# A change to a kernel

A Trainium2 kernel in raw Bass. Each change is traced through the code before it is run; then its result is given, and at the end why.

## The inputs

From the reference program:

~~~python
kernel_name = 'mk_xattn_ffn_d2_seqx_r4_8f49d8'
~~~

The reference program's inputs, by name, type and shape:

~~~text
x: float32 [8, 256, 256]
ctx_768: float32 [8, 256, 192]
mask_BxS_bf1: bool [8, 256]
mask_BxS2_bf1: bool [8, 256]
L0_xattn_Wq: float32 [256, 128]
L0_xattn_Wk: float32 [192, 128]
L0_xattn_Wv: float32 [192, 256]
L0_xattn_W_film_in: float32 [256, 512]
L0_xattn_b_film_in: float32 [512]
L0_xattn_W_film_out: float32 [256, 512]
L0_xattn_b_film_out: float32 [512]
L0_xattn_g_norm_in: float32 [256]
L0_xattn_b_norm_in: float32 [256]
L0_xattn_g_norm_out: float32 [256]
L0_xattn_b_norm_out: float32 [256]
L0_xattn_g_ffn: float32 [256]
L0_xattn_b_ffn: float32 [256]
L0_xattn_W1: float32 [256, 1024]
L0_xattn_b1: float32 [1024]
L0_xattn_W2: float32 [1024, 256]
L0_xattn_b2: float32 [256]
L0_xattn_log_dt: float32 [256]
L0_xattn_A_re: float32 [256, 64]
L0_xattn_A_im: float32 [256, 64]
L0_xattn_C_re: float32 [256, 64]
L0_xattn_C_im: float32 [256, 64]
L0_xattn_D_skip: float32 [256]
L0_xattn_mod_gate: float32 []
L0_ffn_q_nw: float32 [255, 256]
L0_ffn_q_nb: float32 [255]
L0_ffn_q_w1: float32 [256, 256, 16]
L0_ffn_q_b1: float32 [256, 16]
L0_ffn_q_w2: float32 [256, 16, 256]
L0_ffn_q_b2: float32 [256, 256]
L0_ffn_k_nw: float32 [255, 256]
L0_ffn_k_nb: float32 [255]
L0_ffn_k_w1: float32 [256, 256, 16]
L0_ffn_k_b1: float32 [256, 16]
L0_ffn_k_w2: float32 [256, 16, 256]
L0_ffn_k_b2: float32 [256, 256]
L0_ffn_v_nw: float32 [255, 256]
L0_ffn_v_nb: float32 [255]
L0_ffn_v_w1: float32 [256, 256, 16]
L0_ffn_v_b1: float32 [256, 16]
L0_ffn_v_w2: float32 [256, 16, 256]
L0_ffn_v_b2: float32 [256, 256]
L0_ffn_f_nw: float32 [255, 256]
L0_ffn_f_nb: float32 [255]
L0_ffn_f_w1: float32 [256, 256, 16]
L0_ffn_f_b1: float32 [256, 16]
L0_ffn_f_w2: float32 [256, 16, 256]
L0_ffn_f_b2: float32 [256, 256]
L1_xattn_wq: float32 [256, 256]
L1_xattn_bq: float32 [256]
L1_xattn_wk: float32 [192, 256]
L1_xattn_bk: float32 [256]
L1_xattn_wv: float32 [192, 256]
L1_xattn_bv: float32 [256]
L1_xattn_wo: float32 [256, 256]
L1_xattn_bo: float32 [256]
L1_ffn_router_w: float32 [256, 8]
L1_ffn_router_bias: float32 []
L1_ffn_gate_w: float32 [8, 256, 128]
L1_ffn_up_w: float32 [8, 256, 128]
L1_ffn_down_w: float32 [8, 128, 256]
L1_ffn_s_gate_w: float32 [256, 512]
L1_ffn_s_up_w: float32 [256, 512]
L1_ffn_s_down_w: float32 [512, 256]
~~~

## The kernel

This version passes the check below. Parts that the changes do not touch are left out, as marked.

~~~python
from contextlib import ExitStack
import numpy as np
import concourse.bass as bass
from concourse import mybir
ALU = mybir.AluOpType
ACT = mybir.ActivationFunctionType
AX_X = mybir.AxisListType.X
F32 = mybir.dt.float32
BF16 = mybir.dt.bfloat16
I32 = mybir.dt.int32
U8 = mybir.dt.uint8
P = 128
B = 8
S = 256
D = 256
DCTX = 192
CP = DCTX // 2
ST = S // P
DC = D // P
NT = B * ST
H0, DH0, TOPK = 4, 32, 32
# ... lines 22 to 50 left out
def reached(eng, signal, i, k=None):
    eng.wait_ge(signal.s, i * signal.per + (signal.per if k is None else k))
def reached_apart(eng, signal, i, k=None):
    wait_apart(eng, signal.s, i * signal.per + (signal.per if k is None else k))
def released(eng, signal, i):
    eng.wait_ge(signal.s, i * signal.per)
def wait_apart(eng, handle, value):
    eng.to_reg(value)
    eng.wait_ge(handle, 1)
    eng.wait_ge(handle, value)
# ... lines 61 to 71 left out
class Chain:
    def __init__(self, eng, handle, turn=0, per=0):
        self.eng, self.s, self.base, self.per, self.n = eng, handle, turn * per, per, 0
    def mark(self, ins):
        self.n += 1
        ins.then_inc(self.s, 1)
        return self.n
    def wait(self, n=None):
        self.eng.wait_ge(self.s, self.base + (self.n if n is None else n))
    def __call__(self, ins):
        self.mark(ins)
        self.wait()
    def wait_apart(self):
        wait_apart(self.eng, self.s, self.base + self.n)
    def end(self):
        assert self.n == self.per, f"the turn has {self.n} steps"
class Core:
    def __init__(self, nc, ctx, dram):
# ... lines 90 to 94 left out
        self.minus_half = self.sb(ctx, "minus_half", [P, ST])
        self.plus_half = self.sb(ctx, "plus_half", [P, ST])
        self.loads = [self.sem("x_loaded"), self.sem("ctx_loaded")]
        self.setup = self.sem("constants_set")
# ... lines 99 to 104 left out
    def sb(self, ctx, name, shape, dt=F32, side="left"):
        return ctx.enter_context(self.nc.sbuf_tensor(name, shape, dt, side=side))
# ... lines 107 to 123 left out
    def sem(self, name):
        handle = self.nc.alloc_semaphore(name=name)
        self.own.append(handle)
        return handle
# ... lines 128 to 134 left out
    def flag(self, name, per=1):
        return Signal(self.sem(name), per)
def row(ap):
    return ap.rearrange("(a n) -> a n", a=1)
def rstd_of(pool, steps, out, var, minus_half):
    steps(pool.tensor_scalar(out, var, EPS, None, ALU.add))
    return pool.tensor_tensor(out, out, minus_half, ALU.pow)
PARTS = 2 * 32 + 1
UNIT = CP
class FirstWeights:
    LOADS, LATE = 16, 6
    def __init__(self, core, ctx):
        self.dram = core.dram
        def sb(name, shape, dt=F32):
            return core.sb(ctx, "a_" + name, shape, dt)
# ... lines 150 to 153 left out
        bias = sb("biases", [UNIT + 1, 4 * D])
# ... lines 155 to 197 left out
def first_stage(core, ctx, kr, ki, weights, leaves, tokens):
    nc, dram = core.nc, core.dram
    R = H0 * ST
    HALF = R // 2
    HD = D // 2
    with ExitStack() as own:
        def sb(name, shape, dt=F32):
            return core.sb(own, name, shape, dt)
# ... lines 206 to 213 left out
        dcr, dci, etop = shared("s4_dC_a_etop", [[HD], [HD]], [[R, TOPK]])
# ... lines 215 to 228 left out
                        [ST, D], [ST, D], [ST, D], [ST, D], [DC, S], [ST, D], [ST, D]])
        xt = [xt0, xt1]
# ... lines 231 to 241 stand in the diff
        v = [sb(f"a_v{n}", [P, ST, 2 * CP]) for n in range(2)] + [v2]
        xnT, qk, score = sb("a_xnT", [P, DC, S]), sb("a_qk", [P, 2, S]), sb("a_score", [P, R, S])
        top = sb("a_top", [P, R, TOPK])
        nmax, einv = sb("a_nmax", [P, R]), sb("a_einv", [P, R])
# ... lines 246 to 248 left out
        log_in, fields, kdft_in, x_first = (core.sem("s4_" + n) for n in (
            "log_dt_in", "fields_in", "kernel_dft_in", "x_first_in"))
        chain, tables_built, picked = (core.sem("s4_" + n) for n in ("steps", "leaf_tables", "picks"))
        asked, given, g_blank, khalf = (core.sem("s4_" + n) for n in (
            "act_asked", "act_given", "G_blank", "K_half"))
        tables, kdone, kevac, fdone, spectrum_in = (core.sem("s4_" + n) for n in (
            "tables", "k", "k_evac", "f", "spectrum_in"))
        film_set, last_biased = core.sem("a_film_set"), core.sem("a_last_biased")
        turned_ps, turned_sb, folded_ps, folded = (core.sem("a_" + n) for n in (
            "wv_turned_ps", "wv_turned", "film_folded_ps", "film_folded"))
        keys_ps, keys_sb = core.flag("a_keys_ps"), core.flag("a_keys")
# ... lines 260 to 266 stand in the diff
        score_ps, score_sb = sig("a_score_ps"), sig("a_score_sb")
        first8, left, taken = sig("a_max"), sig("a_left"), sig("a_taken")
        exps, ranked, etop_sb = sig("a_exps"), sig("a_ranked"), sig("a_etop")
        shares, scaled, mean_sb = sig("a_shares"), sig("a_scaled", 2), sig("a_mean")
        at_ps, at_sb = sig("a_attnT_ps"), sig("a_attnT_sb")
        ct_ps, ct_sb = sig("a_ctT_ps"), sig("a_ctT_sb")
        fin_ps, fout_ps, fout_sb = sig("a_film_in_ps"), sig("a_film_out_ps", ST), sig("a_film_out", ST)
        x1_sb, spec_ps, spec_sb = sig("a_x1"), sig("a_spec_ps"), sig("a_spec")
        y_sb, y_ps, xt_pre, xt_sb = sig("a_y"), sig("a_y_ps"), sig("a_xt_pre"), sig("a_xt")
        h_var, h_rs, h_sb = sig("a_h_var"), sig("a_h_rstd"), sig("a_h")
        hT_ps, hT_sb = sig("a_hT_ps"), sig("a_hT_sb")
        up_ps, up_sb = sig("a_up_ps", HC), sig("a_up", HC)
        dn_ps, dn_sb = sig("a_down_ps"), sig("a_down")
        o_var, o_rs, o_sb, done = sig("a_o_var"), sig("a_o_rstd"), sig("a_o"), sig("a_done")
# ... lines 281 to 286 stand in the diff
            d = slice(n * HD // 2, (n + 1) * HD // 2)
            return (ksb[NA * q:NA * (q + 1)].rearrange("a (h d) c -> a h d c", h=2)[:, :, d],
                    pk[:, d, :, 2 * q:2 * q + 2].rearrange("a d h c -> a h d c"))
        with nc.Block() as block:
            @block.sync
            def _(sp):
# ... lines 293 to 300 left out
                sp.dma_start(core.x[:, 0:ST], x_in[:, 0:ST]).then_inc(x_first, 16)
                sp.dma_start(core.x[:, ST:], x_in[:, ST:]).then_inc(core.loads[0], 16)
                for c in range(2):
                    sp.dma_start(core.ctxT[:, c, :].rearrange("p (b s) -> p b s", b=B),
                                 dram["ctxT"][:, c * CP:(c + 1) * CP, :].rearrange("b p s -> p b s")
                                 ).then_inc(core.loads[1], 16)
                weights.load(sp)
                sp.dma_start(kdft[:], dram["kernel_dft"]).then_inc(kdft_in, 16)
            @block.gpsimd
# ... lines 310 to 330 stand in the diff
                    do.mark(pool.tensor_tensor(film_t[:], w_s, b_in[:].unsqueeze(1).to_broadcast(
                        [P, DC, D]), ALU.mult))
                    do(pool.tensor_tensor(w_s, w_s, g_in[:].unsqueeze(1).to_broadcast([P, DC, D]),
# ... lines 334 to 338 left out
                    do.wait()
# ... lines 340 to 351 left out
                def bias_remainders():
# ... lines 353 to 356 left out
                    pool.tensor_tensor(down_bias[64:65], down_bias[64:65], parts[64:65],
                                       ALU.subtract).then_inc(bias_rest, 1)
# ... lines 359 to 364 left out
                def step(i):
# ... lines 366 to 369 left out
                    if has(z):
                        x_z = core.x[:, z * ST:(z + 1) * ST, :]
                        biased = pool.tensor_tensor(x_z, x_z, b_out[:].unsqueeze(1)
                                                    .to_broadcast(wide), ALU.add)
                        if z < B - 1:
# ... lines 375 to 382 stand in the diff
                            return
                        reached(pool, o_sb, z)
# ... lines 385 to 394 stand in the diff
                                           xn[m % SLOTS][:], ALU.add).then_inc(xt_pre.s, 1)
                        reached(pool, spec_sb, m)
# ... lines 397 to 403 left out
                        released(pool, y_ps, m)
                        do.mark(pool.tensor_tensor(yspec[:, 0, :], prod[:, 0, :], prod[:, 1, :],
                                                   ALU.subtract))
# ... lines 407 to 412 stand in the diff
                pool.memset(core.plus_half[:], 0.5).then_inc(core.setup, 1)
                pool.wait_ge(core.setup, 4)
# ... lines 415 to 419 left out
                do(pool.memset(half[:], -0.5))
                do(pool.memset(neg_mask[:], NEG_MASK))
                do(pool.memset(pick[:], 0.0))
# ... lines 423 to 430 stand in the diff
                film_gains()
                bias_remainders()
                add_skip()
                step(-1)
                leaves.build(pool, Chain(pool, tables_built))
# ... lines 436 to 438 left out
            def _(act):
                def bias_first():
                    act.activation(parts[:], down_bias[:], ACT.Copy).then_inc(bias_cast, 1)
                def bias_second():
                    act.wait_ge(bias_rest, 1)
                    for r in (slice(32, 64), slice(64, 65)):
                        act.activation(parts[r], down_bias[r], ACT.Copy).then_inc(bias_cast, 1)
                def bias_third():
                    act.wait_ge(bias_rest, 2)
                    act.activation(parts[64:65], down_bias[64:65], ACT.Copy).then_inc(bias_cast, 1)
                def film_folded():
                    act.wait_ge(turned_ps, 1)
                    act.activation(wvT[:], pC[:, :, 0:2 * CP], ACT.Copy).then_inc(turned_sb, 1)
                    for n in range(2):
                        act.wait_ge(folded_ps, n + 1)
                        act.activation(film[n][0:CP], pW[0:CP, 2 * n:2 * n + 2].rearrange(
                            "p c k s -> p c (k s)"), ACT.Copy).then_inc(folded, 1)
                        unit = slice(UNIT, UNIT + 1)
# ... lines 457 to 467 stand in the diff
                        reached(act, xT_ps, f - SLOTS)
                    for t in range(ST):
                        n = f * ST + t
                        last = act.activation(xn[f % SLOTS][:, t, :], core.x[:, n, :], ACT.Identity,
                                              bias=x_off[:, n:n + 1], scale=x_r1[:, n:n + 1])
                    last.then_inc(xn_sb.s, 1)
                def gelus(e, chunks):
                    released(act, dn_ps, e)
                    for c in chunks:
                        reached(act, up_ps, e, c // 2 * 2 + 2)
                        act.activation(act1[:, c, :], pW[:, 2 + c // 2 % 2, c % 2, :], ACT.Gelu,
                                       bias=b1[:, c:c + 1]).then_inc(up_sb.s, 1)
                def values_out(f):
                    reached(act, v_ps, f)
                    act.activation(v[f % SLOTS][:], pB[:, :, 0:2 * CP], ACT.Copy).then_inc(v_sb.s, 1)
                def exponents(b):
                    reached(act, first8, b)
                    released(act, mean_sb, b)
                    for j in range(R):
                        last = act.activation(prob[:, j, :], score[:, j, :], ACT.Exp,
                                              bias=nmax[:, j:j + 1], scale=scale)
                    last.then_inc(exps.s, 1)
                def projected(f):
                    reached(act, xT_ps, f)
                    act.activation(xnT[:], pA[:], ACT.Copy).then_inc(xT_sb.s, 1)
                    reached(act, proj_ps, f)
                    released(act, score_ps, f)
                    own = slice(0, 2 if f < 2 else 1)
# ... lines 496 to 503 stand in the diff
                    for n in range(2):
                        for j in range(n * HALF, (n + 1) * HALF):
                            last = act.activation(prob[:, j, :], prob[:, j, :], ACT.Copy,
                                                  scale=einv[:, j:j + 1])
                        last.then_inc(scaled.s, 1)
                def scores_out(f):
# ... lines 510 to 512 left out
                    act.activation(score[:].rearrange("p (h t) s -> p h t s", h=H0), pW[:],
                                   ACT.Copy).then_inc(score_sb.s, 1)
                def kernel_out(n):
                    act.wait_ge(kdone, n + 1)
                    for q in range(4):
                        act.activation(*k_part(n, q), ACT.Copy).then_inc(khalf, 1)
                def step(i):
                    m, b, f, e, z = i, i + 1, i + 2, i - 1, i - 2
                    if has(m):
                        reached(act, at_ps, m)
                        act.activation(attnT[:], pW[:, 2], ACT.Copy).then_inc(at_sb.s, 1)
                    if has(f):
                        values_out(f)
                    if has(m):
                        reached(act, ct_ps, m)
                        act.activation(ctT[0:CP], pC[0:CP], ACT.Copy).then_inc(ct_sb.s, 1)
                    if has(e):
                        reached(act, h_rs, e)
                        released(act, hT_ps, e)
                        for t in range(ST):
                            last = act.activation(h[:, t, :], xt[e % 2][:, t, :], ACT.Identity,
                                                  bias=off[:, 0, t:t + 1], scale=rstd[:, 0, t:t + 1])
                        last.then_inc(h_sb.s, 1)
                    if has(z):
                        reached(act, o_rs, z)
                        released(act, done, z)
                        for t in range(ST):
                            last = act.activation(out[:, t, :], xr[:, t, :], ACT.Identity,
                                                  bias=off[:, 1, t:t + 1], scale=rstd[:, 1, t:t + 1])
                        last.then_inc(o_sb.s, 1)
                    if has(e):
                        reached(act, hT_ps, e)
                        released(act, up_ps, e)
                        for c in range(DC):
                            last = act.activation(hT[:, c, :], pA[:, c, :], ACT.Identity,
                                                  bias=b_ffn[:, c:c + 1], scale=g_ffn[:, c:c + 1])
# ... lines 549 to 553 left out
                    if has(m):
                        released(act, xt_sb, m)
                        for t in range(ST):
                            reached(act, fout_ps, m, t + 1)
                            act.activation(f_out[:, t, :], (pB, pC)[t][:].rearrange(
                                "p a s -> p (a s)"), ACT.Copy).then_inc(fout_sb.s, 1)
                    if has(e):
                        gelus(e, range(HC // 2))
                    if has(m):
                        reached(act, spec_ps, m)
                        released(act, y_sb, m)
                        act.activation(spec[:], pW[:, 0:2].rearrange("p c k d -> p c (k d)"),
                                       ACT.Copy).then_inc(spec_sb.s, 1)
# ... lines 567 to 575 left out
                act.wait_ge(asked, 1)
                act.activation(em1[:], tmp[6][:], ACT.Tanh, scale=0.5).then_inc(given, 1)
# ... lines 578 to 600 stand in the diff
                bias_second()
                top_exponents(0)
# ... lines 603 to 607 left out
                for t, ps in ((kr, pC), (ki, pH)):
                    act.activation(t[:], ps[:], ACT.Copy).then_inc(spectrum_in, 1)
# ... lines 610 to 615 left out
            def _(dve):
                do = Chain(dve, chain)
                def stats(buffer, mean_var, tiles, src, signal):
                    for t in tiles:
                        do.mark(dve.bn_stats(buffer[:, t, :], src(t)))
                    do.wait_apart()
                    for t in tiles:
                        last = dve.bn_aggr(mean_var[:, t, :], buffer[:, t, :])
                    last.then_inc(signal.s, 1)
                def row_in(r, j):
                    return score[:, j, :] if r == 0 else rest[:, j, :]
                def eight(b, r):
                    if r == 0:
                        reached_apart(dve, score_sb, b)
                        released(dve, exps, b)
                    elif r == 1:
                        reached_apart(dve, left, b)
# ... lines 633 to 639 stand in the diff
                                          ).then_inc(first8.s, 1)
                def take(r, rows, signal=None):
                    do.wait_apart()
                    for j in rows:
                        last = dve.match_replace(rest[:, j, :], top[:, j, 8 * r:8 * r + 8],
                                                 row_in(r, j), NEG_TAKEN)
# ... lines 646 to 656 left out
                def pairs_of(b):
# ... lines 658 to 663 left out
                    released(dve, at_ps, b)
                    dve.tensor_tensor(pair[:], prob[:, 0:HALF], prob[:, HALF:R], ALU.add
                                      ).then_inc(mean_sb.s, 1)
# ... lines 667 to 673 stand in the diff
                        released(dve, h_sb, e - 1 if e else 0)
                        x_e = xt[e % 2]
# ... lines 676 to 678 left out
                        reached_apart(dve, xt_sb, e)
# ... lines 680 to 688 left out
                    if z == B - 1:
# ... lines 690 to 694 left out
                        dve.tensor_tensor(x_z, x_z, out[:], ALU.add).then_inc(done.s, 1)
# ... lines 696 to 698 left out
                    if has(m):
                        reached(dve, fin_ps, m)
                        reached(dve, xn_sb, m)
                        released(dve, spec_ps, m)
# ... lines 703 to 705 left out
                                x1[:, t, :], xn[m % SLOTS][:, t, :], x_r2[:, n:n + 1],
                                pW[:, t, 0, :], ALU.mult, ALU.mult))
# ... lines 708 to 742 stand in the diff
                    do(dve.tensor_scalar(n, c, LOG2E, ROUND, ALU.mult, ALU.add))
                    do(dve.tensor_scalar(n, n, ROUND, None, ALU.subtract))
# ... lines 745 to 760 left out
                def csquare(outr, outi, ar, ai, t0, t1):
# ... lines 762 to 764 left out
                    do.wait()
# ... lines 766 to 771 left out
                dve.tensor_tensor(b, dt[:], aim[:], ALU.mult).then_inc(asked, 1)
                dve.wait_ge(asked, 1)
# ... lines 774 to 777 left out
                do(dve.tensor_scalar(n, n, ROUND, None, ALU.subtract))
                do(dve.scalar_tensor_tensor(r, n, -PI2_A, b, ALU.mult, ALU.add))
# ... lines 780 to 787 stand in the diff
                do(dve.tensor_tensor(sq_, s_quart[:], s_quart[:], ALU.mult))
                do(dve.tensor_scalar(sh, sq_, -2.0, 1.0, ALU.mult, ALU.add))
# ... lines 790 to 804 left out
                do(dve.tensor_tensor(sq_, er, aim[:], ALU.mult))
                do(dve.tensor_tensor(ei, ei, sq_, ALU.subtract))
# ... lines 807 to 813 stand in the diff
                         tr[:, 0:have, d], ti[:, 0:have, d],
                         br[:, d].unsqueeze(1).to_broadcast(wide),
                         bi[:, d].unsqueeze(1).to_broadcast(wide),
# ... lines 817 to 835 left out
                def products():
# ... lines 837 to 839 left out
                    for out, a, b, op in ((gr, cr, nci, ALU.add), (gi, nci, cr, ALU.subtract)):
                        do.mark(dve.tensor_tensor(t0, zr[:], a, ALU.mult))
                        do.mark(dve.tensor_tensor(t1, zi[:], b, ALU.mult))
                        do.wait()
# ... lines 844 to 846 left out
                        do.wait()
# ... lines 848 to 851 left out
                do(dve.tensor_copy(cosb, zr[:, 1, :]))
                do(dve.tensor_copy(sinb, zi[:, 1, :]))
# ... lines 854 to 861 stand in the diff
                r16, i16 = sq[cur][:, 0, :], sq[cur][:, 1, :]
                csquare(r16, i16, r8, i8, sh, sq_)
                for n in range(2):
                    d = slice(n * HD // 2, (n + 1) * HD // 2)
# ... lines 866 to 872 left out
            def _(pe):
# ... lines 874 to 1095 left out
                pe.wait_ge(core.loads[1], 32)
# ... lines 1097 to 1107 left out
                pe.wait_ge(khalf, 8)
                scores(1)
# ... lines 1110 to 1124 stand in the diff
    def __init__(self, core, ctx):
        self.mv = core.sb(ctx, "token_mean_var", [P, NT, 2])
        self.factor = core.sb(ctx, "token_factor", [P, NT])
class Norms:
    def __init__(self, core, ctx, name, kinds, tiles=ST, lasting=False):
        self.core, self.kinds, self.tiles = core, kinds, tiles
        self.st = core.sb(ctx, name + "_stats", [P, tiles, 6])
        self.mv = core.sb(ctx, name + "_mean_var", [P, kinds, tiles, 2])
        self.rstd = core.sb(ctx, name + "_rstd", [P, kinds, tiles])
        self.half = core.sb(ctx, name + "_minus_half", [P, tiles])
        sem = core.lasting_sem if lasting else core.sem
        self.var = Signal(sem(name + "_var"), kinds)
        self.rs = Signal(sem(name + "_rs"), kinds)
    def stats(self, dve, do, n, src):
        for t in range(self.tiles):
            do.mark(dve.bn_stats(self.st[:, t, :], src(t)))
        do.wait_apart()
        for t in range(self.tiles):
            last = dve.bn_aggr(self.mv[:, n, t, :], self.st[:, t, :])
        last.then_inc(self.var.s, 1)
# ... lines 1145 to 1203 left out
        do(pool.affine_select(out=self.tri[:], in_=self.tri[:], compare_op=ALU.is_gt, fill=0.0,
                              base=0, pattern=[[1, P]], channel_multiplier=-1))
# ... lines 1206 to 1210 left out
        do(pool.affine_select(out=here, in_=here, compare_op=ALU.is_ge, fill=0.0, base=0,
                              pattern=[[-WORD, WORDS]], channel_multiplier=1))
        do(pool.affine_select(out=here, in_=here, compare_op=ALU.is_ge, fill=0.0, base=WORD - 1,
                              pattern=[[WORD, WORDS]], channel_multiplier=-1))
# ... lines 1215 to 1244 left out
        self.loads = 0
# ... lines 1246 to 1264 left out
class Routing:
    NF = 3
    ITEMS = B + 2 * B
    def __init__(self, core, ctx, tokens, leaves, places, rows, nw, xnT, banks, spaces):
        self.core, self.tokens, self.leaves = core, tokens, leaves
        self.places, self.rows, self.nw, self.xnT = places, rows, nw, xnT
        def sb(n, shape, dt=F32):
            return core.sb(ctx, "r_" + n, shape, dt)
        self.nb = sb("nb", [P, self.NF, 2])
        self.st, self.hold = sb("stats", [P, NT - NEXT * ST, 6]), sb("hold", [P, ST])
# ... lines 1275 to 1280 left out
        self.loaded = [core.sem(f"r_loaded{f}") for f in range(self.NF)]
        (self.ready, self.var, self.rs, self.norm, self.T_ps, self.T_sb, self.L_ps, self.side_sb,
         self.S_ps, self.leaf_sb, self.G_ps, self.G_sb, self.routed, self.rows_out) = (
            core.sem("r_" + n) for n in ("ready", "var", "factor_out", "norm", "T_ps", "T_sb", "L_ps",
# ... lines 1285 to 1301 left out
    def pool(self, pool):
        do = Chain(pool, self.core.sem("r_pool"))
        for b in range(NEXT, B):
            q = slice(b * ST, (b + 1) * ST)
            wait_apart(pool, self.var, b - NEXT + 1)
            standard_factors(self.core, pool, do, self.tokens.factor[:, q], self.hold[:],
                             self.tokens.mv[:, q, 1]).then_inc(self.rs, 1)
            pool.wait_ge(self.rs, b - NEXT + 1)
    def act_turned(self, act, b):
        act.wait_ge(self.T_ps, b + 1)
        act.activation(self.xnT[:, b], self.psT, ACT.Copy).then_inc(self.T_sb, 1)
# ... lines 1313 to 1324 left out
    def dve_first(self, dve, do):
        self.dve_normal(dve, 0)
        self.dve_normal(dve, 1)
        mv = self.tokens.mv
# ... lines 1329 to 1331 left out
        for t in range(NEXT * ST, NT):
            last = dve.bn_aggr(mv[:, t, :], self.st[:, t - NEXT * ST, :])
            if t % ST == ST - 1:
                last.then_inc(self.var, 1)
        self.leaves.convert(dve, do)
        do(dve.memset(self.places.earlier[:, :, 0, :], 0.0))
    def dve_normal(self, dve, b):
        if b >= NEXT:
            dve.wait_ge(self.var, b - NEXT + 1)
            dve.wait_ge(self.rs, b - NEXT + 1)
# ... lines 1342 to 1362 left out
    def dve_take(self, dve, do, n):
# ... lines 1364 to 1369 left out
        for t in range(b * ST, (b + 1) * ST):
            do.wait()
# ... lines 1372 to 1420 left out
        self.core, self.leaf_i, self.weights = core, leaf_i, weights
# ... lines 1422 to 1434 left out
class Rests:
    def __init__(self, core, ctx, name):
        self.line = core.sb(ctx, name + "_rest", [1, 64], I32)
        self.over = core.sem(name + "_rested")
# ... lines 1439 to 1448 left out
        self.core = core
# ... lines 1450 to 1465 left out
def group_products(core, name, first, nf, leaves, weights, places, rows, beside, gelu=False,
                   tokens=None, ahead=None):
# ... lines 1468 to 1470 left out
    with ExitStack() as own:
        def sb(n, shape, dt=F32):
            return core.sb(own, f"{name}_{n}", shape, dt)
# ... lines 1474 to 1485 left out
        numbered, found_ps, found_in, column_in = (core.sem(f"{name}_{n}") for n in (
# ... lines 1487 to 1501 left out
        counted, count_in, ranked, steps_at, words_ps, words_in = (
            core.sem(f"{name}_{n}") for n in ("counted", "count_in", "ranked", "steps_at", "words_ps",
                                              "words_in"))
        slots_in, chain = core.sem(name + "_slots_in"), core.sem(name + "_steps")
        tile_in = [core.sem(f"{name}_tile_in{n}") for n in range(RING)]
        seeded = [core.sem(f"{name}_seeded{t}") for t in range(NT)]
        stored = [[core.sem(f"{name}_stored{n}_{t}") for t in range(NT)] for n in range(min(nf, 2))]
        x_ps, x_sb, w_sb, h_ps, h_act, h_sb, y_ps, y_sb, blank = (
            core.sem(f"{name}_{n}") for n in ("x_ps", "x_sb", "w_sb", "h_ps", "h_act", "h_sb",
# ... lines 1511 to 1543 left out
        with nc.Block() as block:
# ... lines 1545 to 1637 left out
            def _(act):
# ... lines 1639 to 1656 left out
                def activate(f, u, g):
# ... lines 1658 to 1661 left out
                    act.activation(act_h[n % 2][:], psH[n % 2][:, 0:P],
                                   ACT.Gelu if gelu else ACT.Relu,
                                   bias=weights.b1[:, first + f, bass.ds(g, 1)]
# ... lines 1665 to 1687 left out
            def _(dve):
# ... lines 1689 to 1702 left out
                def steps(f, k):
# ... lines 1704 to 1710 left out
                    else:
# ... lines 1712 to 1714 left out
                        do.wait()
                        do(dve.tensor_reduce(passed[:], below[:], AX_X, ALU.add))
                        dve.tensor_tensor(step[:, f:f + 1], passed[:, 1:2], passed[:, 0:1],
                                          ALU.subtract).then_inc(steps_at, 1)
                def slots(f, k):
                    if k == 0:
                        dve.wait_ge(ranked, f + 1)
# ... lines 1722 to 1770 left out
                def locate(f, k):
# ... lines 1772 to 1788 left out
                    else:
                        half = NT // 2
# ... lines 1791 to 1796 left out
                def found_tokens(f):
# ... lines 1798 to 1805 left out
                    do.wait()
# ... lines 1807 to 1900 left out
            def _(pe):
# ... lines 1902 to 1941 left out
                def rank(f):
# ... lines 1943 to 1947 left out
                    pe.matmul(out[:], core.ones_bf[:],
                              places.earlier[:, f, 0:NT, :].rearrange("p t g -> p (t g)"),
                              start=False, stop=True).then_inc(ranked, 1)
# ... lines 1951 to 2037 left out
def token_attention(core, leaves, weights, places, rows, leaf_i, ahead):
    nc, dram = core.nc, core.dram
    MASKED, SLOTS4 = 127, 4
    with ExitStack() as own:
        def sb(n, shape, dt=F32):
            return core.sb(own, "t_" + n, shape, dt)
# ... lines 2044 to 2077 left out
        with nc.Block() as block:
# ... lines 2079 to 2120 left out
            def _(act):
# ... lines 2122 to 2126 left out
                def weigh(b):
                    act.wait_ge(max_sb, b + 1)
                    for t in range(ST):
                        last = act.activation(p[:, t, :], psS[:, t, :], ACT.Exp,
                                              bias=nmx[:, t:t + 1], scale=float(D) ** -0.5,
                                              accum_out=total[b % 2][:, t:t + 1])
# ... lines 2133 to 2321 left out
HALVES = 2
# ... lines 2323 to 2330 left out
        def sb(n, shape):
            return core.sb(ctx, "c_" + n, shape, side="right")
# ... lines 2333 to 2360 left out
def second_attention(core, weights, last, ahead, moe_front):
    nc, dram = core.nc, core.dram
    QK_SLOTS = 3
    with ExitStack() as own:
        def sb(n, shape, dt=F32):
            return core.sb(own, "c_" + n, shape, dt)
# ... lines 2367 to 2374 left out
        top = sb("max", [P, HALVES, ST, P])
# ... lines 2376 to 2385 left out
        sig = core.flag
        bias_in, norm, done = (sig("c_" + n) for n in ("bias_in", "norm", "done"))
# ... lines 2388 to 2407 left out
        with nc.Block() as block:
# ... lines 2409 to 2414 left out
            def _(pool):
                def tiles(b):
# ... lines 2417 to 2459 left out
            def _(act):
# ... lines 2461 to 2464 left out
                def queries(b, n):
                    reached(act, q_ps, b, n + 1 if b else 2)
                    for c in (2 * n, 2 * n + 1):
                        last = act.activation(qT[b % QK_SLOTS][:, c, :], turns(b)[:, n, :],
                                              ACT.Identity, bias=bq[:, c:c + 1],
                                              scale=own_rows[:, c % 2:c % 2 + 1])
# ... lines 2471 to 2860 left out
MT = 4
# ... lines 2862 to 2864 left out
class MoeWeights:
    LOADS = 13
    def __init__(self, core, ctx):
        self.dram = core.dram
        def sb(n, shape, dt=F32):
            return core.sb(ctx, "m_" + n, shape, dt)
# ... lines 2871 to 2873 left out
        bias = sb("router_bias", [P, 1])
# ... lines 2875 to 2877 left out
    def load(self, sp):
        gate, up, down, router, bias, lower = self.buffers
# ... lines 2880 to 2898 left out
        self.core = core
# ... lines 2900 to 2908 left out
        do = Chain(dve, self.nchain, b, MT)
# ... lines 2910 to 2918 left out
        do = Chain(pool, self.pchain, i, 1)
# ... lines 2920 to 2926 left out
def moe(core, weights, front):
    nc, dram = core.nc, core.dram
    TURNS = B * S // MS
    with ExitStack() as own:
        def sb(n, shape, dt=F32):
            return core.sb(own, "m_" + n, shape, dt)
        gate, up, down, router, bias, lower = weights.buffers
        loaded, N_LOADS = weights.loaded, weights.LOADS
        xnT = front.xnT
        top = sb("max", [P, MT])
# ... lines 2937 to 2946 left out
        sig = core.flag
# ... lines 2948 to 3119 left out
def program(nc, dram):
    with ExitStack() as ctx:
        core = Core(nc, ctx, dram)
        leaf_i = core.sb(ctx, "leaf_rows", [P, NT, 4], I32)
        with ExitStack() as tables:
            leaves = Leaves(core, tables)
            tokens = TokenFactors(core, tables)
# ... lines 3127 to 3150 left out
def _layout(inputs):
    a = {k: np.ascontiguousarray(v) for k, v in inputs.items()}
    def halves(m):
# ... lines 3154 to 3219 left out
~~~

## The check

Each version is built for the chip and then run in the instruction-level simulator with its race detector on. The run must end, and the outputs must be finite and agree with the reference within bounds. A version can fail by a data race, a semaphore race, a deadlock, NaN or inf, wrong values, a read of memory that it has not written, or a refusal by the build. The simulator fills memory that was never written with NaN and refuses most reads of bytes that still belong to an earlier tile.

## Change 1, to the kernel above

~~~diff
--- before.py
+++ after.py
@@ -231,11 +231,13 @@
         vmask, tmask = sb("a_vmask", [P, B * S], BF16), sb("a_tmask", [P, NT])
         parts, pick = sb("a_bias_parts", [PARTS, D], BF16), sb("a_pick", [PARTS, P], BF16)
         wvT = sb("a_wv_turned", [P, DC, 2 * CP])
-        neg_mask, half = sb("a_neg_mask", [P, 1]), sb("a_minus_half", [P, ST])
-        x_st, x_mv = sb("a_x_stats", [P, NT, 6]), sb("a_x_mean_var", [P, NT, 2])
+        neg_mask, half = sb("a_neg_mask", [P, 1]), sb("a_minus_half", [P, NT])
+        x_sum, x_less, x_var1 = (sb("a_x_" + n, [P, NT]) for n in ("sum", "minus_mean", "var"))
+        unread = sb("a_unread", [P, D], BF16)
         x_r1, x_r2 = sb("a_x_rstd", [P, NT]), sb("a_x_rstd_again", [P, NT])
         x_off, x_var2 = sb("a_x_offset", [P, NT]), sb("a_x_norm_var", [P, NT])
-        n_st, n_hold = sb("a_next_stats", [P, ST, 6]), sb("a_next_hold", [P, ST])
+        n_st, n_hold = sb("a_next_stats", [P, NEXT * ST, 6]), sb("a_next_hold", [P, NEXT * ST])
+        n_half = [sb("a_next_" + n, [P, NEXT * ST]) for n in ("minus_half", "plus_half")]
         st, mv = sb("a_stats", [P, 2, ST, 6]), sb("a_mean_var", [P, 2, ST, 2])
         rstd, off = sb("a_rstd", [P, 2, ST]), sb("a_offset", [P, 2, ST])
         xn = [sb(f"a_xn{n}", [P, ST, D]) for n in range(2)] + [xn2]
@@ -260,7 +262,9 @@
         sig = core.flag
         masks, bias_cast, bias_rest = (core.sem("a_" + n) for n in ("masks", "bias_cast",
                                                                     "bias_rest"))
-        x_var, x_rs, xn_sb = sig("a_x_var"), sig("a_x_rstd"), sig("a_xn")
+        x_rs, xn_sb = sig("a_x_rstd"), sig("a_xn")
+        x_summed, x_centred, x_squared = (core.sem("a_x_" + n) for n in ("summed", "centred",
+                                                                         "squared"))
         xT_ps, xT_sb = sig("a_xT_ps"), sig("a_xT_sb")
         proj_ps, proj_sb = sig("a_proj_ps"), sig("a_proj_sb")
         v_ps, v_sb = sig("a_v_ps"), sig("a_v_sb")
@@ -281,6 +285,8 @@
         n_var = sig("a_next_var")
         def has(n):
             return 0 <= n < B
+        def tiles_of(group):
+            return slice(*(ST * b for b in ((0, 1), (1, 2), (2, B))[group]))
         STEPS = range(-2, B + 2)
         scale = float(DH0) ** -0.5
         def k_part(n, q):
@@ -310,21 +316,28 @@
             def _(pool):
                 do = Chain(pool, core.sem("a_pool_steps"))
                 wide = [P, ST, D]
-                def factors(f):
-                    q, n = slice(f * ST, (f + 1) * ST), ST
-                    reached_apart(pool, x_var, f)
-                    do(rstd_of(pool, do, x_r1[:, q], x_mv[:, q, 1], half[:, 0:n]))
-                    do.mark(pool.tensor_tensor(x_off[:, q], x_mv[:, q, 0], x_r1[:, q], ALU.mult))
-                    do(pool.tensor_tensor(x_var2[:, q], x_mv[:, q, 1], x_r1[:, q], ALU.mult))
-                    do.mark(pool.tensor_scalar(x_off[:, q], x_off[:, q], -1.0, None, ALU.mult))
-                    do.mark(pool.tensor_tensor(x_var2[:, q], x_var2[:, q], x_r1[:, q], ALU.mult))
-                    do.wait_apart()
+                def centres(group):
+                    q = tiles_of(group)
+                    pool.wait_ge(x_summed, group + 1)
+                    pool.tensor_scalar(x_less[:, q], x_sum[:, q], -1.0 / D, None, ALU.mult
+                                       ).then_inc(x_centred, 1)
+                def factors(group):
+                    q = tiles_of(group)
+                    n = q.stop - q.start
+                    pool.wait_ge(x_squared, group + 1)
+                    pool.wait_ge(x_centred, group + 1)
+                    do(pool.tensor_scalar(x_var1[:, q], x_var1[:, q], 1.0 / D, None, ALU.mult))
+                    do(rstd_of(pool, do, x_r1[:, q], x_var1[:, q], half[:, 0:n]))
+                    do.mark(pool.tensor_tensor(x_off[:, q], x_less[:, q], x_r1[:, q], ALU.mult))
+                    do(pool.tensor_tensor(x_var2[:, q], x_var1[:, q], x_r1[:, q], ALU.mult))
+                    do(pool.tensor_tensor(x_var2[:, q], x_var2[:, q], x_r1[:, q], ALU.mult))
                     rstd_of(pool, do, x_r2[:, q], x_var2[:, q], half[:, 0:n]).then_inc(x_rs.s, 1)
-                def next_factors(n):
-                    reached_apart(pool, n_var, n)
-                    q = slice(n * ST, (n + 1) * ST)
-                    do(standard_factors(core, pool, do, tokens.factor[:, q], n_hold[:],
-                                        tokens.mv[:, q, 1]))
+                def next_factors(first, end):
+                    reached_apart(pool, n_var, end - 1)
+                    q = slice(first * ST, end * ST)
+                    n = q.stop - q.start
+                    do(standard_factors(core, pool, do, tokens.factor[:, q], n_hold[:, 0:n],
+                                        tokens.mv[:, q, 1], [h[:, 0:n] for h in n_half]))
                 def film_gains():
                     pool.wait_ge(folded, 4)
                     w_s, w_h = film[0][:, :, 0:D], film[0][:, :, D:2 * D]
@@ -375,8 +388,7 @@
                             do.mark(biased)
                         else:
                             biased.then_inc(last_biased, 1)
-                            for n in range(NEXT - 2, NEXT):
-                                next_factors(n)
+                            next_factors(NEXT - 2, NEXT)
                         released(pool, o_sb, z)
                         root(1, o_var, o_rs, z)
                         if z == B - 1:
@@ -385,10 +397,6 @@
                         do(pool.tensor_tensor(out[:], out[:], g_out[:].unsqueeze(1)
                                               .to_broadcast(wide), ALU.mult))
                         pool.tensor_tensor(x_z, x_z, out[:], ALU.add).then_inc(done.s, 1)
-                    if ST <= i + 3 < B:
-                        factors(i + 3)
-                    if 0 <= i - 4 < NEXT - 2:
-                        next_factors(i - 4)
                     if has(m):
                         reached(pool, fout_sb, m)
                         pool.tensor_tensor(f_out[:, :, D:2 * D], f_out[:, :, D:2 * D],
@@ -407,6 +415,8 @@
                         do(pool.tensor_tensor(yspec[:, 1, :], prod[:, 2, :], prod[:, 3, :],
                                               ALU.add))
                         pool.tensor_copy(yspec[:, 0, 0:1], yspec[:, 0, 0:1]).then_inc(y_sb.s, 1)
+                    if m == B - 1:
+                        next_factors(0, NEXT - 2)
                 pool.memset(core.ident[:], 0.0).then_inc(core.setup, 1)
                 pool.memset(core.ones_bf[:], 1.0).then_inc(core.setup, 1)
                 pool.memset(core.minus_half[:], -0.5).then_inc(core.setup, 1)
@@ -423,8 +433,11 @@
                 for n in range(3):
                     do(pool.memset(pick[32 * n:32 * n + 1], 1.0))
                 pool.tensor_copy(neg_mask[:], neg_mask[:]).then_inc(picked, 1)
-                factors(0)
-                factors(1)
+                for n, value in enumerate((-0.5, 0.5)):
+                    do(pool.memset(n_half[n][:], value))
+                for group in range(3):
+                    centres(group)
+                    factors(group)
                 pool.wait_ge(tables, 2)
                 pool.wait_ge(fields, 16 * 5)
                 pool.wait_ge(loaded, 16 * N_LOADS)
@@ -457,11 +470,30 @@
                         act.activation(film[n][unit, 0, :], bias[unit, 2 * D * n:2 * D * (n + 1)],
                                        ACT.Copy).then_inc(folded, 1)
                 def keys_out(n):
+                    if n == 0:
+                        act.wait_ge(asked, 3)
                     reached(act, keys_ps, n)
                     act.activation(keys[:, 2 * n:2 * n + 2, :], (pC, pH)[n % 2][:], ACT.Copy
                                    ).then_inc(keys_sb.s, 1)
+                alone = Chain(act, core.sem("a_act_sums"))
+                def sums(group):
+                    q = tiles_of(group)
+                    for t in range(q.start, q.stop):
+                        alone(act.activation(unread[:], core.x[:, t, :], ACT.Copy,
+                                             accum_out=x_sum[:, t:t + 1]))
+                    act.activation(unread[:, 0:1], unread[:, 0:1], ACT.Copy).then_inc(x_summed, 1)
+                    act.wait_ge(x_summed, group + 1)
+                def squares(group):
+                    act.wait_ge(x_centred, group + 1)
+                    q = tiles_of(group)
+                    for t in range(q.start, q.stop):
+                        alone(act.activation(unread[:], core.x[:, t, :], ACT.Square,
+                                             bias=x_less[:, t:t + 1],
+                                             accum_out=x_var1[:, t:t + 1]))
+                    act.activation(unread[:, 0:1], unread[:, 0:1], ACT.Copy).then_inc(x_squared, 1)
+                    act.wait_ge(x_squared, group + 1)
                 def x_normal(f):
-                    reached(act, x_rs, f)
+                    reached(act, x_rs, min(f, 2))
                     if f >= SLOTS:
                         reached(act, x1_sb, f - SLOTS)
                         reached(act, xt_pre, f - SLOTS)
@@ -496,8 +528,10 @@
                     act.activation(qk[:, own], pB[:, own], ACT.Copy).then_inc(proj_sb.s, 1)
                 def top_exponents(b):
                     reached(act, ranked, b)
-                    act.activation(etop[:], etop[:], ACT.Exp, scale=scale
-                                   ).then_inc(etop_sb.s, 1)
+                    for j in range(R):
+                        last = act.activation(etop[:, j, :], top[:, j, :], ACT.Exp,
+                                              bias=nmax[:, j:j + 1], scale=scale)
+                    last.then_inc(etop_sb.s, 1)
                 def scaled_shares(b):
                     reached(act, shares, b)
                     reached(act, exps, b)
@@ -578,23 +612,29 @@
                 act.wait_ge(asked, 2)
                 act.activation(s_half[:], bhalf[:], ACT.Sin).then_inc(given, 1)
                 act.activation(s_quart[:], bhalf[:], ACT.Sin, scale=0.5).then_inc(given, 1)
+                act.wait_ge(x_first, 16)
+                sums(0)
+                squares(0)
                 act.wait_ge(loaded, 16 * N_LOADS)
                 act.wait_ge(picked, 1)
                 act.activation(vmask[:], vmask8[:], ACT.Identity, bias=neg_mask[:, 0:1],
                                scale=-NEG_MASK).then_inc(masks, 1)
                 act.activation(tmask[:], tmask8[:], ACT.Copy, scale=1.0 / H0).then_inc(masks, 1)
-                act.wait_ge(x_first, 16)
                 x_normal(0)
                 values_out(0)
                 projected(0)
+                act.wait_ge(core.loads[0], 16)
+                sums(1)
                 scores_out(0)
+                squares(1)
                 film_folded()
-                act.wait_ge(core.loads[0], 16)
                 x_normal(1)
                 values_out(1)
                 projected(1)
                 for n in range(B // 2 - 1):
                     keys_out(n)
+                sums(2)
+                squares(2)
                 exponents(0)
                 kernel_out(0)
                 bias_first()
@@ -633,7 +673,11 @@
                     else:
                         do.wait_apart()
                     for j in range(R):
-                        do.mark(dve.max(top[:, j, 8 * r:8 * r + 8], row_in(r, j)))
+                        last = dve.max(top[:, j, 8 * r:8 * r + 8], row_in(r, j))
+                        if r == 3 and j == R - 1:
+                            last.then_inc(ranked.s, 1)
+                        else:
+                            do.mark(last)
                     if r == 0:
                         do.wait()
                         dve.tensor_scalar(nmax[:], top[:, :, 0], -scale, None, ALU.mult
@@ -667,7 +711,7 @@
                 def step(i):
                     m, b, e, z = i, i + 1, i - 1, i - 2
                     if z == B - 1:
-                        next_stats(NEXT - 1)
+                        next_stats(NEXT - 2, NEXT)
                     if has(e):
                         reached(dve, y_ps, e)
                         reached(dve, xt_pre, e)
@@ -708,35 +752,28 @@
                         do.wait()
                         dve.tensor_tensor(x1[:], x1[:], pW[:, 0:2, 1, :], ALU.add
                                           ).then_inc(x1_sb.s, 1)
-                    if ST <= i + 3 < B:
-                        x_stats(i + 3)
-                    if 0 <= i - 3 < NEXT - 1:
-                        next_stats(i - 3)
+                    if m == B - 1:
+                        next_stats(0, NEXT - 2)
                     if has(b):
                         for r in (1, 2):
                             eight(b, r)
                             take(r, range(R))
                         eight(b, 3)
-                        do.wait()
-                        released(dve, etop_sb, b)
-                        dve.tensor_tensor(etop[:], top[:], top[:, :, 0].unsqueeze(2)
-                                          .to_broadcast([P, R, TOPK]), ALU.subtract
-                                          ).then_inc(ranked.s, 1)
+                        reached(dve, ranked, b)
                         take(3, range(HALF))
                         shares_of(b)
                         take(3, range(HALF, R), taken)
                         pairs_of(b)
-                def next_stats(n):
-                    reached(dve, done, n)
-                    released(dve, n_var, n)
-                    for t in range(ST):
-                        do.mark(dve.bn_stats(n_st[:, t, :], core.x[:, n * ST + t, :]))
+                def next_stats(first, end):
+                    reached(dve, done, end - 1)
+                    tiles = range(first * ST, end * ST)
+                    for t in tiles:
+                        do.mark(dve.bn_stats(n_st[:, t, :], core.x[:, t, :]))
                     do.wait_apart()
-                    for t in range(ST):
-                        last = dve.bn_aggr(tokens.mv[:, n * ST + t, :], n_st[:, t, :])
-                    last.then_inc(n_var.s, 1)
-                def x_stats(f):
-                    stats(x_st, x_mv, range(f * ST, (f + 1) * ST), lambda t: core.x[:, t, :], x_var)
+                    for t in tiles:
+                        last = dve.bn_aggr(tokens.mv[:, t, :], n_st[:, t, :])
+                        if t % ST == ST - 1:
+                            last.then_inc(n_var.s, 1)
                 def exp(out, x):
                     c, n, r, p = (t[:] for t in tmp[:4])
                     do(dve.tensor_scalar(c, x, -87.0, 88.0, ALU.max, ALU.min))
@@ -780,8 +817,6 @@
                 do(dve.scalar_tensor_tensor(r, n, -PI2_B, r, ALU.mult, ALU.add))
                 do(dve.scalar_tensor_tensor(r, n, -PI2_C, r, ALU.mult, ALU.add))
                 dve.tensor_scalar(r, r, 3.1415925, -3.1415925, ALU.min, ALU.max).then_inc(asked, 1)
-                dve.wait_ge(x_first, 16)
-                x_stats(0)
                 dve.wait_ge(given, 3)
                 do(dve.scalar_tensor_tensor(em1[:], ea[:], 1.0, em1[:], ALU.add, ALU.mult))
                 sh, sq_, cm1, cosb, sinb, er, ei, den = (t[:] for t in tmp)
@@ -807,7 +842,8 @@
                 do(dve.tensor_tensor(er, sh, den, ALU.mult))
                 do(dve.tensor_tensor(ei, ei, den, ALU.mult))
                 cmul(dcr[:], dci[:], cre[:], cim[:], er, ei, sh, sq_)
-                do(dve.tensor_scalar(dci[:], dci[:], -1.0, None, ALU.mult))
+                dve.tensor_scalar(dci[:], dci[:], -1.0, None, ALU.mult).then_inc(asked, 1)
+                dve.wait_ge(asked, 3)
                 def extend(tr, ti, have, br, bi, d=slice(0, HD)):
                     wide = [P, have, d.stop - d.start]
                     cmul(tr[:, have:2 * have, d], ti[:, have:2 * have, d],
@@ -854,8 +890,6 @@
                 z8 = powers(zr, zi, NCP, (cosb, sinb))
                 do(dve.tensor_copy(cosb, z8[0]))
                 do(dve.tensor_copy(sinb, z8[1]))
-                dve.wait_ge(core.loads[0], 16)
-                x_stats(1)
                 dve.wait_ge(g_blank, 2)
                 products()
                 r8, i8, cur = powers(wr, wi, NA // 4, (cosb, sinb))
@@ -1110,15 +1144,16 @@
                 spectrum_products()
                 for i in STEPS[2:]:
                     step(i)
-def standard_factors(core, pool, do, out, hold, var):
-    do(rstd_of(pool, do, out, var, core.minus_half[:]))
+def standard_factors(core, pool, do, out, hold, var, halves=None):
+    minus, plus = halves or (core.minus_half[:], core.plus_half[:])
+    do(rstd_of(pool, do, out, var, minus))
     do(pool.tensor_tensor(hold, var, out, ALU.mult))
     do.mark(pool.tensor_tensor(hold, hold, out, ALU.mult))
     do.wait_apart()
     do(pool.tensor_scalar(hold, hold, D / (D - 1), None, ALU.mult))
-    do.mark(pool.tensor_tensor(hold, hold, core.plus_half[:], ALU.pow))
+    do.mark(pool.tensor_tensor(hold, hold, plus, ALU.pow))
     do.wait_apart()
-    do(rstd_of(pool, do, hold, hold, core.minus_half[:]))
+    do(rstd_of(pool, do, hold, hold, minus))
     return pool.tensor_tensor(out, out, hold, ALU.mult)
 NEXT = B - 1
 class TokenFactors:
~~~

### Trace

1. The hunks in order.
- Buffers: `half` grows to `[P, NT]`. `x_st`, `x_mv` give way to `x_sum`, `x_less`, `x_var1` and a bf16 `unread`. `n_st`, `n_hold` grow to 14 tiles and `n_half` is a new pair.
- Semaphores: `x_var` goes. `x_summed`, `x_centred`, `x_squared` and `a_act_sums` come.
- `tiles_of(group)` names tiles 0-1, 2-3 and 4-15.
- Pool: `centres`, a grouped `factors`, `next_factors(first, end)` with new call places.
- ACT: `sums`, `squares`, a wait on `asked` in `keys_out`, `min(f, 2)` in `x_normal`, `top_exponents` from `top` and `nmax`, and a new prelude order.
- DVE: the last max of round 3 raises `ranked`, the subtract into `etop` is gone, `next_stats` is grouped, `x_stats` is gone, and `dci`'s negation raises `asked`.
- `standard_factors` takes optional halves.

2. Group bounds. `slice(*(ST*b for b in ...))` gives slice(0,2), slice(2,4), slice(4,16), which is 16 tiles in all. `factors(2)` has n=12 and reads `half[:, 0:12]` of 16 columns, all written by `do(pool.memset(half[:], -0.5))`. These indices are in bounds.

3. Does `sums(0)` read x before it lands? `act.wait_ge(x_first, 16)` precedes it, and that DMA carries tiles 0 and 1. `sums(1)` and `sums(2)` follow `act.wait_ge(core.loads[0], 16)`, which covers the rest. Full increments of 16 mean landed data by the Trainium skill's DMA page, and these are two separate semaphores. Closed.

4. Handshake, group 0. Each Copy writes one column of `x_sum`, and `alone` waits for each. The trailing Copy raises `x_summed` to 1. Pool waits for 1, writes `x_less[:, 0:2]`, and raises `x_centred` to 1. ACT waits for 1 and reads `x_less` as bias. The squares write `x_var1`, and `x_squared` becomes 1. Pool waits on both `x_squared` and its own `x_centred` before using either buffer. Group 2 does the same with value 3 over 12 tiles. Each semaphore has one incrementing engine, and the next increment follows the round trip, so no other increment can satisfy a wait.

5. `unread` is rewritten by every activation. Could two overlap? `alone` waits after each, and `act.wait_ge(x_summed, group + 1)` and its twin wait after the small trailing Copy. Its column 0 is written by the full-width activation before it is read. No overlap remains.

6. Operand legality. `unread` is bf16 but both accumulator outputs are fp32 `[P, 1]` columns. The Trainium skill's activation-table page says the accumulator adds the fp32 results, so the bf16 output does not round the sum. Square takes a per-partition bias, which ACTIVATE allows. The kernel already uses `accum_out` with Exp. The skill says the accumulator output works the same whichever table is read.

7. Arithmetic. `x_less = -sum/D`. Square with this bias accumulates the sum of (x-mean)^2, and `x_var1/D` is the variance. `x_off = x_less * r1` is already negative, so the removed multiply by -1 is accounted for. `x_var2 = var*r1*r1` matches the old chain. `rstd_of` adds EPS and takes the power. The last operation raises `x_rs`. Values agree.

8. Readers of the factors. `x_normal(0)` waits for 1, `x_normal(1)` for 2, and f=2..7 for 3. Batches 2 to 7 are all group 2. Good.

9. Can the prelude deadlock? Pool raises `picked` before `centres(0)`. ACT has issued Tanh and both Sin before `sums(0)`. It then needs `picked` and `x_rs` 1, which `factors(0)` gives, and then reaches `sums(1)` and `squares(1)`, which feed `x_normal(1)`. `keys_out(0)` needs `asked` 3. DVE raises 1 and 2, waits `given` 3, which ACT has already supplied, and raises 3 at `dci`. Then `sums(2)` and `squares(2)` run while Pool waits in group 2. Pool's film and bias work follows. `folded` 4 was supplied earlier by `film_folded`, and `bias_first` comes after `squares(2)`, so that exchange is still reachable. The PE lines for keys and the source of `g_blank` are left out. No printed line makes the keys need later Pool work.

10. Removal of `x_stats(1)` also removed an order: ACT's `x_normal(1)`, `values_out(1)`, `projected(1)` and `keys_out` used to follow DVE's `z8` copies. Which memory relied on that? `xn` and `v` slots 1 are separate `sb` tiles, as are `xnT` and `qk`. `keys` is declared in lines left out and may share space with DVE setup data. The new `asked` 3 wait sits exactly there, after the `cmul` reading `cre`, `cim`, `er`, `ei`. Whether some shared range is used later by DVE cannot be told from the printed lines. This stays a risk, not a finding.

11. `asked` on DVE itself: the negation no longer goes through `do`, yet later DVE work may read `dci`. `dve.wait_ge(asked, 3)` follows at once. Same-engine reads need such a wait by the Trainium skill's Vector page, and it is present.

12. Round 3 of the maxima. For R=8, rows 0 to 6 are marked and row 7 raises `ranked`. `reached(dve, ranked, b)` covers row 7, and `take(3)` begins with `do.wait_apart()` for the other seven. `match_replace` therefore has all of `top[:, j, 24:32]`. Rounds 0 to 2 were waited for earlier by the chain.

13. ACT reads `top` and `nmax` now. Could `eight(b+1, 0)` overwrite them? `released(dve, exps, b+1)` covers only `exponents(b)`. However `shares_of(b)` runs before the next batch on DVE and consumes `etop`; its wait on `etop_sb` is in left-out lines. Its sum needs that result, and the old version also had ACT produce it there. `take(3)` only reads `top` alongside ACT. exp(scale*top + nmax) with nmax = -scale*top0 equals the old value.

14. `etop` shares space with `dcr` and `dci`. Its first writer is now ACT, gated by `ranked` 1 from DVE's batch 0, the same place where DVE formerly wrote it. The removed `released(dve, etop_sb, b)` guarded the DVE write that is gone. ACT's write for b follows `ranked` b+1, raised after DVE's `shares_of(b-1)`. Closed.

15. Next-stage statistics. At i=7 DVE calls `next_stats(0, 5)`: it waits `done` 5, raised by Pool in step 6 (z=4), and raises `n_var` five times. Pool at the end of step 7 waits for 5. At i=9 DVE calls `next_stats(5, 7)`: `done` 7 comes from Pool step 8 (z=6), and `n_var` reaches 7. Pool waits for 7 before `released(pool, o_sb, 7)`. No cycle: neither DVE call needs Pool work of its own step.

16. `n_st` has 14 tiles, indexed 0 to 13, and the two calls use disjoint parts. `n_hold[:, 0:10]` then `[:, 0:4]` are reused on Pool after a `do` wait. `n_half` is memset in full, each behind `do`. All seven batches get a factor.

17. Overwriting of `core.x` by Pool's bias add: Pool is past `x_squared` 3, so all square reads are finished. DVE reads x in `next_stats` only after `done`. Closed.

18. Space: net growth is 56-512+192+512+288+48+112 = 696 bytes per partition, and three more semaphores. Neither total can be formed, but both growths are small.

19. Forecast: no printed line gives a fault. The riskiest new access is ACT's earlier write of `keys`, closed as far as visible by `act.wait_ge(asked, 3)`; next is ACT's read of `top`, closed by `ranked` and the use of `etop` before the next batch. A race through a hidden shared buffer is the main remaining way to fail. The version should pass.

Verdict before the run: it passes the check (chance of passing: 75 in 100).

### Result

The version passed the check. It also gave the right result on a Trainium2 chip.

## Why change 1 passed

A near version failed with a data race:

~~~text
RaceCondition: Single-core race (core 0)
WRITE(s4_fields_a_keys) without proper synchronization with prior op READ(s4_fields_a_keys) which is DVE instruction #57, but this WRITE is only synchronized with DVE instructions through #39.
Prior Instruction I-1635 : DVE TensorTensor wait:S[s4_steps]>=54 out=[dt.float32@s4_steps_a_film_set+768:[[1024, 128], [1, 128]]] in=[dt.float32@s4_Z_im_a_third_set+128:[[1024, 128], [1, 128]], dt.float32@s4_fields_a_keys_set+128:[[1536, 128], [1, 128]]] op=AluOpType.mult  update:S[s4_steps]++1
[cut]
~~~

From that version to this one:

~~~diff
--- before.py
+++ after.py
@@ -471,4 +471,6 @@
                                        ACT.Copy).then_inc(folded, 1)
                 def keys_out(n):
+                    if n == 0:
+                        act.wait_ge(asked, 3)
                     reached(act, keys_ps, n)
                     act.activation(keys[:, 2 * n:2 * n + 2, :], (pC, pH)[n % 2][:], ACT.Copy
@@ -841,5 +843,6 @@
                 do(dve.tensor_tensor(ei, ei, den, ALU.mult))
                 cmul(dcr[:], dci[:], cre[:], cim[:], er, ei, sh, sq_)
-                do(dve.tensor_scalar(dci[:], dci[:], -1.0, None, ALU.mult))
+                dve.tensor_scalar(dci[:], dci[:], -1.0, None, ALU.mult).then_inc(asked, 1)
+                dve.wait_ge(asked, 3)
                 def extend(tr, ti, have, br, bi, d=slice(0, HD)):
                     wide = [P, have, d.stop - d.start]
~~~

The weak place is ACT's first write of `keys`. The message names its buffer `s4_fields_a_keys`, so `keys` shares bytes with the input fields that DVE reads while it builds the tables. That layout is in lines left out.

Earlier, ACT's `x_normal(1)` waited for `factors(1)`, which waited for DVE's `x_stats(1)`, issued after the `z8` copies. So every earlier DVE read of the fields came before `keys_out(0)`. With the sums on ACT that order is gone.

The near version shows it: ACT's write was ordered with DVE only through #39, while DVE #57, a multiply reading `s4_fields_a_keys_set`, was still unordered. #39 is likely the producer of `asked` 2, the last DVE count that ACT awaited there. #57 is likely one of the products before the negation of `dci`.

This version lets that negation raise `asked` to 3, and `keys_out` waits `act.wait_ge(asked, 3)` when n is 0. The negation comes after `cmul(dcr[:], dci[:], cre[:], cim[:], ...)` in DVE's queue and depends on its result. DVE keeps its own order with `dve.wait_ge(asked, 3)`. The deciding rule, reuse of bytes only after an ordered last read, comes from the message. The simulator pass and the separate chip run agree.

The trace in hindsight. The forecast was right. Step 10 decided it: it saw that removing `x_stats(1)` removed an order, that `keys` may share space, and that the `asked` 3 wait stands there, but left the sharing as a risk. The near version's message confirms it, and the pass settles that no later DVE read of those bytes is unordered.

Recounted: 696 bytes, three net semaphores, `n_var` 5 then 7, `done` 5 then 7, `folded` 4.

Step 12 covers DVE's use of `top` but not ACT's read of rows 0 to 6, which only the eighth max signals; the run raised nothing there. Steps 9, 10 and 13 rested partly on left-out lines: the PE side, the `keys` layout and the `etop_sb` wait.

To carry over. When work moves off an engine and its signal to another engine goes with it, list every later write on the waiting engine that the old signal ordered by side effect, above all first writes to buffers sharing bytes with setup data, and see that each is covered by a wait.
